# A change to a kernel

A Trainium2 kernel in raw Bass. Each change is traced through the code before it is run; then its result is given, and at the end why.

## The inputs

From the reference program:

~~~python
kernel_name = 'mk_seq_postln_d1_jaxref_r8_73ab13'
~~~

The reference program's inputs, by name, type and shape:

~~~text
L0_attn_x: float32 [2, 1024, 256]
L0_attn_qkv: float32 [256, 768]
L0_attn_o_proj: float32 [256, 256]
L0_attn_gamma: float32 [256]
L0_attn_beta: float32 [256]
L0_ffn_wq: float32 [256, 2048]
L0_ffn_bq: float32 [2048]
L0_ffn_wk: float32 [256, 2048]
L0_ffn_bk: float32 [2048]
L0_ffn_wv: float32 [256, 2048]
L0_ffn_bv: float32 [2048]
L0_ffn_wo: float32 [2048, 256]
L0_ffn_bo: float32 [256]
L0_ffn_ln1_w: float32 [256]
L0_ffn_ln1_b: float32 [256]
L0_ffn_ln2_w: float32 [256]
L0_ffn_ln2_b: float32 [256]
L0_ffn_w_gate: float32 [256, 4]
L0_ffn_we1: float32 [4, 256, 256]
L0_ffn_be1: float32 [4, 256]
L0_ffn_we2: float32 [4, 256, 256]
L0_ffn_be2: float32 [4, 256]
~~~

## The kernel

This version passes the check below. Parts that the changes do not touch are left out, as marked.

~~~python
from contextlib import ExitStack
import numpy as np
import concourse.bass as bass
from concourse import mybir
F32 = mybir.dt.float32
F32R = mybir.dt.float32r
BF16 = mybir.dt.bfloat16
ALU = mybir.AluOpType
ACT = mybir.ActivationFunctionType
AX = mybir.AxisListType
P = 128
BATCH, T, D = 2, 1024, 256
NT = T // P
KD = D // P
HEADS, HD = 16, 128
# ... lines 16 to 18 left out
CH = 512
NC = T // CH
TC = CH // P
MASKED = -1e30
S1_SCALE = 1.0 / 16.0
HEAD_SCALE = float(1.0 / np.sqrt(HD))
THETA = 10000.0
SECTIONS = ("S1", "PRO", "BODY", "LAST", "POST")
TG0 = [0, 1, 2, 3, 4, 6, 8, 10]
TG = [[i + 1] if i < 4 else [4, i - 3] for i in range(NT)]
NTG = 12
KEYS = [[(0, 256)], [(0, 256)], [(0, 384)], [(0, 512)],
# ... lines 31 to 39 stand in the diff
def _attention_uses(h, fills, ends):
    pv = lambda c: [("pv", x, c) for x in ((0, 1) if h is None else (h,))]
    wo = lambda c: [("wo", h, c, g) for g in range(2)]
    uses = []
    for i in range(NT):
        if i == TC:
            uses += pv(0)
        if i == TC + 1:
# ... lines 48 to 63 stand in the diff
class Count:
    def __init__(self, sem, s1=0, pro=0, body=0, last=0, post=0, step=1, lead=0):
        self.sem, self.body, self.step, self.lead = sem, body, step, lead
        n = dict(zip(SECTIONS, (s1, pro, body * (PAIRS - 1), last, post)))
        self.first = {s: sum(n[x] for x in SECTIONS[:k]) for k, s in enumerate(SECTIONS)}
        self.batch = sum(n.values())
    def at(self, w, n):
        passed = self.lead + self.first[w.section] + n + 1
        assert passed > 0
        return w.base(self.batch * self.step, self.body * self.step) + passed * self.step
class Where:
    def __init__(self, eng, b, section, it=0):
        self.eng, self.b, self.section, self.it, self.known = eng, b, section, it, {}
    def base(self, batch, turn):
        if (batch, turn) not in self.known:
            turns = self.it * turn if self.section == "BODY" else 0
            self.known[batch, turn] = self.eng.snap(self.b * batch + turns)
        return self.known[batch, turn]
    def place(self, use):
        return SHARED[self.section].index(use)
def build(nc, A):
    with ExitStack() as ctx:
# ... lines 86 to 109 left out
        stage = sb("stage", [P, NT, D])
        rows = sb("rows", [P, NT, D])
        acc = sb("acc", [P, NT, D])
# ... lines 113 to 119 left out
        v_hi = sb("v_hi", [P, NT, D], F32R)
# ... lines 121 to 164 left out
        x_ld = counted("x_ld", s1=2, step=16)
# ... lines 166 to 181 left out
        v_w = counted("v_w", lead=1, s1=1, pro=1, body=1)
# ... lines 183 to 186 left out
        s1_lo = counted("s1_lo", s1=8)
        qb_done = counted("qb_done", pro=6, body=8, last=2)
# ... lines 189 to 196 left out
        qk_lo_done = counted("qk_lo_done", pro=6, body=8, last=2)
        def slot_of(w, n):
            return (QK_SLOT0[w.section] + n) % QK_SLOTS
        def group_of(w, n):
            return QK["BODY" if n < 0 else w.section][n]
# ... lines 202 to 205 left out
        v_staged = counted("v_staged", s1=4, pro=4, body=4)
        v_hi_done = [counted("vA_hi", s1=2, pro=2, body=2), counted("vB_hi", s1=2, body=2, last=2)]
# ... lines 208 to 240 left out
        def _(sp):
            w_attn = A["L0_attn_qkv"]
            def first_loads():
                for dst, src in ((cos_t[:, :], A["rope_cos"]), (sin_t[:, :], A["rope_sin"])):
                    sp.dma_start(dst, src).then_inc(const_ld, 16)
                with nc.allow_non_contiguous_dma(reason="a few short vectors, once"):
                    for m, name in enumerate(("attn_gamma", "ffn_ln1_w", "ffn_ln2_w")):
                        sp.dma_start(ln_w[:, m, :], A["L0_" + name].rearrange("(k p) -> p k", p=P)).then_inc(const_ld, 16)
                    for m, name in enumerate(("attn_beta", "ffn_ln1_b", "ffn_ln2_b")):
                        sp.dma_start(ln_b[:, m, :], A["L0_" + name].rearrange("(k p) -> p k", p=P)).then_inc(const_ld, 16)
                    sp.dma_start(be1[:, :, :].rearrange("p e i -> p (e i)"),
                                 A["L0_ffn_be1"].rearrange("e (i p) -> p (e i)", p=P)).then_inc(const_ld, 16)
                    sp.dma_start(w_gate[:, :, :], A["L0_ffn_w_gate"].rearrange("(k p) e -> p k e", p=P)).then_inc(const_ld, 16)
                    sp.dma_start(bo[:, 0, :], A["L0_ffn_bo"].partition_broadcast(P)).then_inc(const_ld, 16)
            def at(offset):
                return offset if isinstance(offset, int) else sp.snap(offset)
            def load_qk(w, h, head):
                cols = bass.ds(at(head * HD), HD)
                sp.wait_ge(qk_w[h].sem, qk_w[h].at(w, -1))
                sp.dma_start(wqk_st[:, h, 0], A["L0_ffn_wq"][:, cols].rearrange("(k p) n -> p k n", p=P)).then_inc(qk_ld[h].sem, 16)
                sp.dma_start(wqk_st[:, h, 1], A["L0_ffn_wk"][:, cols].rearrange("(k p) n -> p k n", p=P)).then_inc(qk_ld[h].sem, 16)
                sp.dma_start(bqk_st[:, h, 0:1], A["L0_ffn_bq"][cols].unsqueeze(1)).then_inc(qk_ld[h].sem, 16)
                sp.dma_start(bqk_st[:, h, 1:2], A["L0_ffn_bk"][cols].unsqueeze(1)).then_inc(qk_ld[h].sem, 16)
            def load_v(w, pair):
                cols = bass.ds(at(pair * 2 * HD), 2 * HD)
                sp.wait_ge(v_staged.sem, v_staged.at(w, -1))
                sp.dma_start(wv_st[:, :, :], A["L0_ffn_wv"][:, cols].rearrange("(k p) n -> p k n", p=P)).then_inc(v_ld.sem, 16)
                sp.dma_start(bv[:, 0, :], A["L0_ffn_bv"][cols].partition_broadcast(P)).then_inc(v_ld.sem, 16)
            def load_wo(w, h, head):
                rows_ = bass.ds(at(head * HD), HD)
                sp.wait_ge(wo_w[h].sem, wo_w[h].at(w, -1))
                sp.dma_start(wo_st[:, h, :], A["L0_ffn_wo"][rows_, :]).then_inc(wo_ld[h].sem, 16)
            def swap(w, n):
                sp.wait_ge(qb_done.sem, qb_done.at(w, n))
                x = slot_of(w, n)
                half = HD // 2
                sp.dma_start(qs[0:half, x, :], qb[half:HD, x, :]).then_inc(swapped[x].sem, 16)
                sp.dma_start(qs[half:HD, x, :], qb[0:half, x, :]).then_inc(swapped[x].sem, 16)
            first_loads()
            sp.sem_inc(stored.sem, 16)
            with sp.Fori(0, BATCH) as b:
# ... lines 282 to 285 left out
                sp.dma_start(stage[:, :, :], x_rows).then_inc(x_ld.sem, 16)
                for h in range(2):
                    sp.wait_ge(qk_w[h].sem, qk_w[h].at(w, -1))
                    for j in range(2):
                        cols = slice(j * D + h * HD, j * D + (h + 1) * HD)
                        sp.dma_start(wqk_st[:, h, j], w_attn[:, cols].rearrange("(k p) n -> p k n", p=P)).then_inc(qk_ld[h].sem, 16)
                sp.wait_ge(v_w.sem, v_w.at(w, -1))
                sp.dma_start(wv_st[:, :, :], w_attn[:, 2 * D:3 * D].rearrange("(k p) n -> p k n", p=P)).then_inc(v_ld.sem, 16)
                for h in range(2):
                    sp.wait_ge(wo_w[h].sem, wo_w[h].at(w, -1))
                    sp.dma_start(wo_st[:, h, :], A["L0_attn_o_proj"][h * P:(h + 1) * P, :]).then_inc(wo_ld[h].sem, 16)
                sp.wait_ge(v_split[1].sem, v_split[1].at(w, 1))
                sp.dma_start(stage[:, :, :], x_rows).then_inc(x_ld.sem, 16)
# ... lines 299 to 321 left out
                sp.dma_start(stage[:, :, :].rearrange("p (e k) n -> p e k n", k=KD),
                             A["L0_ffn_we1"].rearrange("e (k p) n -> p e k n", p=P)).then_inc(we_ld.sem, 16)
                w = Where(sp, b, "POST")
                sp.wait_ge(we_lo.sem, we_lo.at(w, -1))
                sp.dma_start(stage[:, :, :].rearrange("p (e k) n -> p e k n", k=KD),
                             A["L0_ffn_we2"].rearrange("e (k p) n -> p e k n", p=P)).then_inc(we_ld.sem, 16)
                sp.wait_ge(rope_done.sem, rope_done.at(w, -1))
                sp.dma_start(be2[:, :, :], A["L0_ffn_be2"].partition_broadcast(P)).then_inc(be2_ld.sem, 16)
# ... lines 330 to 334 left out
        def _(pool):
# ... lines 336 to 363 left out
            def low_v_weights(w):
                pool.wait_ge(v_w_hi.sem, v_w_hi.at(w, 0))
                flat = "p k n -> p (k n)"
                pool.tensor_tensor(wv_lo[:, :, :].rearrange(flat), wv_st[:, :, :].rearrange(flat),
                                   wv_hi[:, :, :].rearrange(flat).bitcast(F32), ALU.subtract).then_inc(v_w.sem, 1)
            def low_wo(w, h):
                pool.wait_ge(wo_w_hi[h].sem, wo_w_hi[h].at(w, 0))
                pool.tensor_tensor(wo_lo[:, h], wo_st[:, h], wo_hi[:, h].bitcast(F32), ALU.subtract).then_inc(wo_w[h].sem, 1)
            def low_values(w, h):
                for c in range(NC):
                    pool.wait_ge(v_hi_done[h].sem, v_hi_done[h].at(w, c))
                    tiles, cols = slice(TC * c, TC * (c + 1)), slice(h * HD, (h + 1) * HD)
                    pool.tensor_tensor(v_lo[:, tiles, cols], stage[:, tiles, cols], v_hi[:, tiles, cols].bitcast(F32),
                                       ALU.subtract).then_inc(v_split[h].sem, 1)
# ... lines 378 to 384 stand in the diff
                h, g = group_of(w, n)
                pool.wait_ge(qk_hi_done.sem, qk_hi_done.at(w, n))
                hi, lo = ((q_hi, q_lo), (k_hi, k_lo))[g // 2]
# ... lines 388 to 399 stand in the diff
                hi = (q_hi, k_hi)[n]
                pool.tensor_tensor(lo[:, :, :].rearrange("p h n -> p (h n)"), stage[:, :, :].rearrange("p t n -> p (t n)"),
                                   hi[:, :, :].rearrange("p h n -> p (h n)").bitcast(F32),
                                   ALU.subtract).then_inc(we_lo.sem, 1)
            for count in (*qk_w, v_w, *wo_w, we_lo):
                pool.sem_inc(count.sem, count.lead)
            with pool.Fori(0, BATCH) as b:
                w = Where(pool, b, "S1")
# ... lines 408 to 410 left out
                low_v_weights(w)
                low_wo(w, 0)
                low_wo(w, 1)
                low_values(w, 0)
                low_values(w, 1)
                w = Where(pool, b, "PRO")
                scale_biases(w, 0, 3)
                low_qk_weights(w, 0)
                low_v_weights(w)
                scale_biases(w, 1, 3)
                low_qk_weights(w, 1)
# ... lines 422 to 460 stand in the diff
                low_expert(w, 1)
                for n in range(16):
                    pool.wait_ge(mid_hi.sem, mid_hi.at(w, n))
# ... lines 464 to 467 left out
        def _(act):
# ... lines 469 to 480 left out
            def add_bias(w, n):
                h, g = group_of(w, n)
                act.wait_ge(qk_mm.sem, qk_mm.at(w, n))
                if w.section != "PRO" or n >= QK_SLOTS:
                    act.wait_ge(qk_lo_done.sem, qk_lo_done.at(w, n - QK_SLOTS))
                j = g // 2
                act.activation(qb[:, slot_of(w, n), :], ps_m[:, w.place(("qk", h, g)) % 2, :], ACT.Identity,
                               bias=bqk[:, h, j:j + 1], scale=(HEAD_SCALE, 1.0)[j]).then_inc(qb_done.sem, 1)
            def high_qk(w, n):
                h, g = group_of(w, n)
                act.wait_ge(rope_done.sem, rope_done.at(w, n))
                hi = (q_hi, k_hi)[g // 2]
                act.activation(hi[:, h, g % 2 * CH:(g % 2 + 1) * CH], qb[:, slot_of(w, n), :],
                               ACT.Copy).then_inc(qk_hi_done.sem, 1)
            def high_qk_weights(w, h, last_dma, use):
                act.wait_ge(qk_ld[h].sem, qk_ld[h].at(w, last_dma))
                act.wait_ge(qk_mm.sem, qk_mm.at(w, use))
                flat = "p j k n -> p (j k n)"
                act.activation(wqk_hi[:, h].rearrange(flat), wqk_st[:, h].rearrange(flat),
                               ACT.Copy).then_inc(qk_w_hi[h].sem, 1)
            def high_v_weights(w, last_dma):
                act.wait_ge(v_ld.sem, v_ld.at(w, last_dma))
                act.wait_ge(v_mm.sem, v_mm.at(w, -1))
                flat = "p k n -> p (k n)"
                act.activation(wv_hi[:, :, :].rearrange(flat), wv_st[:, :, :].rearrange(flat),
                               ACT.Copy).then_inc(v_w_hi.sem, 1)
            def high_wo(w, h, use):
# ... lines 508 to 519 stand in the diff
                    act.wait_ge(t_mm.sem, t_mm.at(w, (n - i) // 8 * NTG + TG0[i - 1] - 1))
                elif w.section != "S1":
                    act.wait_ge(t_mm.sem, t_mm.at(w, (n - i) // 8 * NTG - (1 if i else 3)))
# ... lines 523 to 525 left out
            def high_p(w, t0, i):
                for j, size in enumerate(TG[i]):
                    n = t0 + TG0[i] + j
                    act.wait_ge(t_mm.sem, t_mm.at(w, n))
                    first = 4 * j + (4 if i < 4 else 0)
                    act.activation(pT_hi[:, first:first + size, i % 4 * P:(i % 4 + 1) * P],
                                   ps_t[:, n % 2, 0:size * P].rearrange("p (j q) -> p j q", q=P),
                                   ACT.Copy).then_inc(t_hi.sem, 1)
# ... lines 534 to 540 stand in the diff
                    elif ahead:
                        exponent(w, n0 + NT, 0, 1 - a)
                    if i == TC:
                        for j, (h, use) in enumerate(outs):
                            high_o(w, pv0 + j, h, ("pv", use, 0))
                    high_p(w, t0, i)
                    for other in others.get(i, ()):
# ... lines 548 to 553 stand in the diff
                    add_bias(w, n)
            def high_expert(w, n):
                act.wait_ge(we_ld.sem, we_ld.at(w, 0))
# ... lines 557 to 559 left out
                act.activation(hi[:, :, :].rearrange("p h n -> p (h n)"), stage[:, :, :].rearrange("p t n -> p (t n)"),
                               ACT.Copy).then_inc(we_hi.sem, 1)
            with act.Fori(0, BATCH) as b:
                w = Where(act, b, "S1")
                high_qk_weights(w, 0, 1, -1)
                high_qk_weights(w, 1, 1, -1)
                high_v_weights(w, 0)
                high_wo(w, 0, -1)
                high_wo(w, 1, -1)
# ... lines 569 to 620 stand in the diff
                act.wait_ge(gate_in.sem, gate_in.at(w, 0))
                act.activation(prob4[:, :, :], logit[:, :, :], ACT.Exp).then_inc(gate_exp.sem, 1)
                act.wait_ge(gate_in.sem, gate_in.at(w, 1))
# ... lines 624 to 632 left out
        def _(dve):
# ... lines 634 to 660 left out
            def low_qk_s1(w, n):
                dve.wait_ge(s1_hi.sem, s1_hi.at(w, n))
                hi, lo = ((q_hi, q_lo), (k_hi, k_lo))[n % 4 // 2]
                cols = slice(n % 2 * CH, (n % 2 + 1) * CH)
                dve.scalar_tensor_tensor(lo[:, n // 4, cols], ps_m[:, n % 2, :], S1_SCALE if n % 4 < 2 else 1.0,
                                         hi[:, n // 4, cols].bitcast(F32), ALU.mult,
                                         ALU.subtract).then_inc(s1_lo.sem, 1)
            def stage_values(w, g):
                dve.wait_ge(v_mm.sem, v_mm.at(w, g))
                src = ps_m[:, w.place(("v", g)) % 2, :].rearrange("p (t n) -> p t n", n=D)
                dst = stage[:, 2 * g:2 * g + 2, :]
                if w.section == "S1":
                    dve.tensor_copy(dst, src).then_inc(v_staged.sem, 1)
# ... lines 674 to 680 stand in the diff
                dve.wait_ge(cos_done.sem, cos_done.at(w, n))
                dve.tensor_tensor(qb[:, x, :], qb[:, x, :], qs[:, x, :], ALU.add).then_inc(rope_done.sem, 1)
            def row_max(w, n, i, a):
                dve.wait_ge(s_mm.sem, s_mm.at(w, n))
                k = (i + 1) * P
                dve.tensor_reduce(nmax[:, a, i:i + 1], ps_s[:, :, :].rearrange("p a n -> p (a n)")[:, i % 2 * T:i % 2 * T + k],
                                  AX.X, ALU.max, negate=True).then_inc(max_done.sem, 1)
            def low_p(w, t0, i):
                for j, size in enumerate(TG[i]):
                    n = t0 + TG0[i] + j
                    dve.wait_ge(t_hi.sem, t_hi.at(w, n))
                    first = 4 * j + (4 if i < 4 else 0)
                    part = (slice(None), slice(first, first + size), slice(i % 4 * P, (i % 4 + 1) * P))
                    dve.tensor_tensor(pT_lo[part], ps_t[:, n % 2, 0:size * P].rearrange("p (j q) -> p j q", q=P),
                                      pT_hi[part].bitcast(F32), ALU.subtract).then_inc(t_lo.sem, 1)
            def low_o(w, n, h, use):
                dve.wait_ge(o_hi.sem, o_hi.at(w, n))
                dve.tensor_tensor(oT_lo[:, h, :], ps_m[:, w.place(use) % 2, :], oT_hi[:, h, :].bitcast(F32),
                                  ALU.subtract).then_inc(o_lo.sem, 1)
            def accumulate(w, a, c, wo0, r0, use, base):
                dve.wait_ge(exp_done.sem, exp_done.at(w, (r0 // 2) * NT + TC * c + TC - 1))
                dve.reciprocal(rinv[:, a, TC * c:TC * (c + 1)], rsum[:, a, TC * c:TC * (c + 1)]).then_inc(rinv_done.sem, 1)
                dve.wait_ge(rinv_done.sem, rinv_done.at(w, r0 + c))
                for g in range(2):
                    n = wo0 + 2 * c + g
                    dve.wait_ge(wo_mm.sem, wo_mm.at(w, n))
                    if w.section != "S1":
                        dve.wait_ge(acc_done.sem, acc_done.at(w, n - 4))
                    for t in range(2):
                        tile = TC * c + 2 * g + t
                        last = dve.scalar_tensor_tensor(
                            acc[:, tile, :], ps_m[:, w.place(("wo", use, c, g)) % 2, t * D:(t + 1) * D],
                            rinv[:, a, tile:tile + 1], base[:, tile, :], ALU.mult, ALU.add)
                    last.then_inc(acc_done.sem, 1)
            def attention(w, a, n0, t0, pv0, wo0, r0, outs, use, ropes, values, base, ahead):
                for i in range(NT):
                    if i + 2 < NT:
                        row_max(w, n0 + i + 2, i + 2, a)
                    elif ahead:
                        row_max(w, n0 + i + 2, i + 2 - NT, 1 - a)
                    if i == TC:
                        for j, h in enumerate(outs):
                            low_o(w, pv0 + j, h, ("pv", h, 0))
                    if i == TC + 1:
                        accumulate(w, a, 0, wo0, r0, use, base)
                    low_p(w, t0, i)
                    if i in ropes:
                        rotate(w, ropes[i])
                    if i in values:
                        if values[i] == 0:
                            dve.wait_ge(v_split[1].sem, v_split[1].at(w, 1))
                        stage_values(w, values[i])
                for j, h in enumerate(outs):
                    low_o(w, pv0 + len(outs) + j, h, ("pv", h, 1))
                accumulate(w, a, 1, wo0, r0, use, base)
# ... lines 736 to 777 left out
            def mix(w, u):
                c, e = u // EXPERTS, u % EXPERTS
                for g in range(2):
# ... lines 781 to 784 left out
                    for t in range(2):
                        tile = TC * c + 2 * g + t
                        last = dve.scalar_tensor_tensor(acc[:, tile, :], ps_s[:, n % 4, t * D:(t + 1) * D],
                                                        comb[:, tile, e:e + 1], acc[:, tile, :], ALU.mult, ALU.add)
                    last.then_inc(mixed.sem, 1)
                dve.wait_ge(mixed.sem, mixed.at(w, 2 * u + 1))
                for t in range(TC):
                    tile = TC * c + t
                    last = dve.scalar_tensor_tensor(acc[:, tile, :], be2[:, e, :], comb[:, tile, e:e + 1],
                                                    acc[:, tile, :], ALU.mult, ALU.add)
                last.then_inc(bias2.sem, 1)
            with dve.Fori(0, BATCH) as b:
                w = Where(dve, b, "S1")
                dve.wait_ge(x_ld.sem, x_ld.at(w, 0))
                dve.wait_ge(stored.sem, stored.at(w, -1))
                norm(w, 0, stage, rows)
# ... lines 801 to 810 stand in the diff
                dve.wait_ge(acc_done.sem, acc_done.at(w, -1))
                dve.tensor_tensor(acc[:, :, :], acc[:, :, :], stage[:, :, :], ALU.add).then_inc(added.sem, 1)
                dve.wait_ge(added.sem, added.at(w, 0))
                norm(w, 0, acc, x1)
                dve.wait_ge(norm_rows.sem, norm_rows.at(w, 7))
# ... lines 816 to 836 stand in the diff
                norm(w, 0, acc, rows)
                split_norm(w)
                dve.wait_ge(gate_mm.sem, gate_mm.at(w, 0))
                gating(w)
                dve.tensor_tensor(acc[:, :, :], acc[:, :, :], x1[:, :, :], ALU.add).then_inc(added.sem, 1)
# ... lines 842 to 851 left out
                norm(w, 1, acc, rows)
        @block.tensor
        def _(pe):
            pe.wait_ge(const_done, 3)
            pe.wait_ge(const_ld, 16 * SETUP_DMAS)
            def product(out, lhs, rhs, first, last):
                for k, (x, y) in enumerate(((0, 0), (0, 1), (1, 0))):
                    ins = pe.matmul(out, lhs[x], rhs[y], start=first and k == 0, stop=last and k == 2)
                return ins
            def norm_transpose(w, first_row):
                for u in range(4):
                    c, k = u // 2, u % 2
                    pe.wait_ge(norm_rows.sem, norm_rows.at(w, first_row + TC * (c + 1) - 1))
                    for t in range(TC):
                        last = pe.transpose(ps_s[:, u, t * P:(t + 1) * P], rows[:, TC * c + t, k * P:(k + 1) * P], ident[:, :])
                    last.then_inc(norm_T.sem, 1)
            def shared_bank(w, use):
                n = w.place(use)
                if n >= 2:
# ... lines 871 to 876 stand in the diff
                kind = SHARED[section][n][0]
                before = sum(u[0] == kind for u in SHARED[section][:n])
                if kind == "qk":
                    return (s1_lo if section == "S1" else qb_done), before
                return {"v": v_staged, "pv": o_lo, "wo": acc_done, "mid": gelu_done}[kind], before
            def project_qk(w, n):
                h, g = group_of(w, n)
                out = shared_bank(w, ("qk", h, g))
# ... lines 885 to 890 left out
            def project_v(w, g):
                out = shared_bank(w, ("v", g))
                for t in range(2):
                    rows_ = slice((2 * g + t) * P, (2 * g + t + 1) * P)
                    for k in range(KD):
                        last = product(out[:, t * D:(t + 1) * D], (hT_hi[:, k, rows_], hT_lo[:, k, rows_]),
                                       (wv_hi[:, k, :], wv_lo[:, k, :]), k == 0, k == KD - 1)
                last.then_inc(v_mm.sem, 1)
            def scores(w, n, i, halves):
                if w.section != "S1" or i >= 2:
                    pe.wait_ge(exp_done.sem, exp_done.at(w, n - 2))
                tile = slice(i * P, (i + 1) * P)
                for piece, (k0, width) in enumerate(KEYS[i]):
                    bank = ps_s[:, i % 2 * 2 + piece, :]
                    diagonal = k0 <= i * P < k0 + width
                    for m, h in enumerate(halves):
                        last = product(bank[:, 0:width], (q_hi[:, h, tile], q_lo[:, h, tile]),
                                       (k_hi[:, h, k0:k0 + width], k_lo[:, h, k0:k0 + width]),
                                       m == 0, m == len(halves) - 1 and not diagonal)
                    if diagonal:
                        last = pe.matmul(bank[:, i * P - k0:(i + 1) * P - k0], ident_bf[:, :], mask_bf[:, :],
                                         start=False, stop=True)
                last.then_inc(s_mm.sem, 1)
# ... lines 914 to 924 left out
            def outputs(w, c, h, t0):
                out = shared_bank(w, ("pv", h, c))
                pe.wait_ge(t_lo.sem, t_lo.at(w, t0 + (3, NTG - 1)[c]))
                tiles = TC * (c + 1)
                for j in range(tiles):
                    off = min(max(0, j - TC * c), 2) * P
                    slot = j + (4 if c == 0 else 0)
                    vals = slice(h * HD, (h + 1) * HD)
                    last = product(out[:, off:CH], (v_hi[:, j, vals], v_lo[:, j, vals]),
                                   (pT_hi[:, slot, off:CH], pT_lo[:, slot, off:CH]), j == 0, j == tiles - 1)
                last.then_inc(pv_mm.sem, 1)
            def out_project(w, c, halves, use, pv):
                for g in range(2):
                    out = shared_bank(w, ("wo", use, c, g))
                    if g == 0:
                        pe.wait_ge(o_lo.sem, o_lo.at(w, pv))
                    for t in range(2):
                        tile = slice((2 * g + t) * P, (2 * g + t + 1) * P)
                        for m, h in enumerate(halves):
# ... lines 944 to 952 stand in the diff
                        ahead(i + 2 - NT)
                    if i == TC:
                        v_ready(0)
                        for h in halves:
                            outputs(w, 0, h, t0)
                    if i == TC + 1:
                        wo_ready()
                        out_project(w, 0, halves, use, pv0 + np_ - 1)
                    transposes(w, n0 + i, t0, i)
                    for other in fill.get(i, ()):
                        other()
                for other in ends[:1]:
                    other()
                v_ready(1)
                for h in halves:
                    outputs(w, 1, h, t0)
                for other in ends[1:]:
                    other()
                out_project(w, 1, halves, use, pv0 + 2 * np_ - 1)
            for count in (v_mm, qk_mm, pv_mm, wo_mm):
                pe.sem_inc(count.sem, count.lead)
            with pe.Fori(0, BATCH) as b:
                w = Where(pe, b, "S1")
                norm_transpose(w, 0)
                pe.wait_ge(norm_lo.sem, norm_lo.at(w, 3))
                for n in range(8):
# ... lines 979 to 1012 stand in the diff
                            pe.wait_ge(ready.sem, ready.at(w, 0))
                        project_qk(w, n)
                    def values(g, ready=None):
                        if ready:
                            pe.wait_ge(ready.sem, ready.at(w, 0))
                        project_v(w, g)
                    fill_a = {0: [lambda: project(0)], 1: [lambda: project(1)]}
                    fill_b, ends_a, ends_b = {}, (), ()
                    if more:
                        for g, i in enumerate(V_STEPS["A"]):
                            fill_a[i] = [lambda g=g: values(g, None if g else v_w)]
                        ends_a = (lambda: project(2, qk_w[0]), lambda: project(3))
                        fill_b = {0: [lambda: project(4)], 1: [lambda: project(5)]}
                        for g, i in enumerate(V_STEPS["B"]):
# ... lines 1027 to 1041 stand in the diff
                    pair(Where(pe, b, "BODY", it), True)
                pair(Where(pe, b, "LAST"), False)
                w = Where(pe, b, "POST")
                norm_transpose(w, 0)
                pe.wait_ge(norm_lo.sem, norm_lo.at(w, 3))
                for t in range(NT):
                    for k in range(KD):
                        last = pe.matmul(ps_t[:, 0, t * EXPERTS:(t + 1) * EXPERTS],
                                         hf[:, k, t // TC, t % TC * P:(t % TC + 1) * P], w_gate[:, k, :],
# ... lines 1051 to 1108 left out
~~~

## The check

Each version is built for the chip and then run in the instruction-level simulator with its race detector on. The run must end, and the outputs must be finite and agree with the reference within bounds. A version can fail by a data race, a semaphore race, a deadlock, NaN or inf, wrong values, a read of memory that it has not written, or a refusal by the build. The simulator fills memory that was never written with NaN and refuses most reads of bytes that still belong to an earlier tile.

## Change 1, to the kernel above

~~~diff
--- before.py
+++ after.py
@@ -31,9 +31,9 @@
         [(0, 512), (512, 256)], [(0, 512), (512, 256)], [(0, 512), (512, 384)], [(0, 512), (512, 512)]]
 QK = {
     "S1": [(h, g) for h in range(2) for g in range(4)],
-    "PRO": [(0, 0), (0, 1), (0, 2), (0, 3), (1, 0), (1, 1)],
-    "BODY": [(1, 2), (1, 3), (0, 0), (0, 1), (0, 2), (0, 3), (1, 0), (1, 1)],
-    "LAST": [(1, 2), (1, 3)],
+    "PRO": [(0, 0), (0, 2), (0, 1), (0, 3), (1, 0), (1, 2)],
+    "BODY": [(1, 1), (1, 3), (0, 0), (0, 2), (0, 1), (0, 3), (1, 0), (1, 2)],
+    "LAST": [(1, 1), (1, 3)],
 }
 QK_SLOTS = 4
 QK_SLOT0 = {"PRO": 0, "BODY": len(QK["PRO"]) % QK_SLOTS, "LAST": len(QK["PRO"]) % QK_SLOTS}
@@ -48,16 +48,16 @@
             uses += wo(0)
         uses += fills.get(i, [])
     return uses + ends[:1] + pv(1) + ends[1:] + wo(1)
-FILL_B = {0: [("qk", 1, 2)], 1: [("qk", 1, 3)]}
-FILL_A = {0: [("qk", 0, 2)], 1: [("qk", 0, 3)]}
-V_STEPS = {"A": (5, 6), "B": (2, 3)}
+FILL_B = {0: [("qk", 1, 1)], 1: [("qk", 1, 3)]}
+FILL_A = {0: [("qk", 0, 1)], 1: [("qk", 0, 3)]}
+V_STEPS = {"A": (6, 7), "B": (3, 6)}
 SHARED = {
     "S1": [("qk", *x) for x in QK["S1"]] + [("v", g) for g in range(4)] + _attention_uses(None, {}, []),
-    "PRO": [("qk", *x) for x in QK["PRO"]] + [("v", g) for g in range(4)],
+    "PRO": [("qk", *x) for x in QK["PRO"][:4]] + [("v", g) for g in range(4)] + [("qk", *x) for x in QK["PRO"][4:]],
     "BODY": _attention_uses(0, {**FILL_B, **{i: [("v", g)] for g, i in enumerate(V_STEPS["A"])}},
-                            [("qk", 0, 0), ("qk", 0, 1)])
+                            [("qk", 0, 0), ("qk", 0, 2)])
     + _attention_uses(1, {**FILL_A, **{i: [("v", 2 + g)] for g, i in enumerate(V_STEPS["B"])}},
-                      [("qk", 1, 0), ("qk", 1, 1)]),
+                      [("qk", 1, 0), ("qk", 1, 2)]),
     "LAST": _attention_uses(0, FILL_B, []) + _attention_uses(1, {}, []),
     "POST": [("mid", n) for n in range(2 * 2 * EXPERTS)],
 }
@@ -378,7 +378,7 @@
             def rotate(w, n):
                 x = slot_of(w, n)
                 pool.wait_ge(swapped[x].sem, swapped[x].at(w, swap_event(w, n)))
-                c = n % 2
+                c = group_of(w, n)[1] % 2
                 pool.tensor_tensor(qs[:, x, :], qs[:, x, :], sin_t[:, c * CH:(c + 1) * CH],
                                    ALU.mult).then_inc(rot_done.sem, 1)
             def low_qk(w, n):
@@ -388,12 +388,6 @@
                 cols = slice(g % 2 * CH, (g % 2 + 1) * CH)
                 pool.tensor_tensor(lo[:, h, cols], qb[:, slot_of(w, n), :], hi[:, h, cols].bitcast(F32),
                                    ALU.subtract).then_inc(qk_lo_done.sem, 1)
-            def rope(w, groups):
-                for k, n in enumerate(groups):
-                    rotate(w, n)
-                    if k:
-                        low_qk(w, groups[k - 1])
-                low_qk(w, groups[-1])
             def low_expert(w, n):
                 pool.wait_ge(we_hi.sem, we_hi.at(w, 0))
                 lo = (q_lo, k_lo)[n]
@@ -422,39 +416,53 @@
                 norm_power(w, 0)
                 norm_power(w, 1)
                 low_wo(w, 0)
-                rope(w, (0, 1, 2, 3))
+                rotate(w, 0)
+                rotate(w, 1)
+                low_qk(w, 0)
+                rotate(w, 2)
+                low_qk(w, 1)
+                rotate(w, 3)
+                low_qk(w, 2)
                 low_values(w, 0)
+                low_qk(w, 3)
                 with pool.Fori(0, PAIRS - 1) as it:
                     w = Where(pool, b, "BODY", it)
                     rotate(w, -2)
+                    rotate(w, -1)
                     low_values(w, 1)
-                    rotate(w, -1)
+                    rotate(w, 0)
                     low_qk(w, -2)
-                    rotate(w, 0)
+                    rotate(w, 1)
                     low_qk(w, -1)
-                    rotate(w, 1)
+                    low_v_weights(w)
                     low_qk(w, 0)
-                    low_v_weights(w)
-                    low_qk(w, 1)
                     scale_biases(w, 0, 3)
                     low_qk_weights(w, 0)
                     low_wo(w, 1)
-                    rope(w, (2, 3, 4, 5))
+                    low_qk(w, 1)
+                    rotate(w, 2)
+                    rotate(w, 3)
+                    rotate(w, 4)
+                    low_qk(w, 2)
+                    rotate(w, 5)
+                    low_qk(w, 3)
+                    low_qk(w, 4)
                     scale_biases(w, 1, 3)
                     low_qk_weights(w, 1)
                     low_values(w, 0)
                     low_wo(w, 0)
+                    low_qk(w, 5)
                 w = Where(pool, b, "LAST")
                 rotate(w, -2)
+                rotate(w, -1)
                 low_values(w, 1)
-                rotate(w, -1)
+                rotate(w, 0)
                 low_qk(w, -2)
-                rotate(w, 0)
+                rotate(w, 1)
                 low_qk(w, -1)
-                rotate(w, 1)
                 low_qk(w, 0)
+                low_wo(w, 1)
                 low_qk(w, 1)
-                low_wo(w, 1)
                 low_expert(w, 0)
                 w = Where(pool, b, "POST")
                 norm_power(w, 0)
@@ -508,12 +516,11 @@
                 act.wait_ge(wo_ld[h].sem, wo_ld[h].at(w, 0))
                 act.wait_ge(wo_mm.sem, wo_mm.at(w, use))
                 act.activation(wo_hi[:, h], wo_st[:, h], ACT.Copy).then_inc(wo_w_hi[h].sem, 1)
-            def high_values(w, h, staged, used):
+            def high_values(w, h, c, staged, used):
                 act.wait_ge(pv_mm.sem, pv_mm.at(w, used))
-                for c in range(NC):
-                    act.wait_ge(v_staged.sem, v_staged.at(w, staged[c]))
-                    tiles, cols = slice(TC * c, TC * (c + 1)), slice(h * HD, (h + 1) * HD)
-                    act.activation(v_hi[:, tiles, cols], stage[:, tiles, cols], ACT.Copy).then_inc(v_hi_done[h].sem, 1)
+                act.wait_ge(v_staged.sem, v_staged.at(w, staged))
+                tiles, cols = slice(TC * c, TC * (c + 1)), slice(h * HD, (h + 1) * HD)
+                act.activation(v_hi[:, tiles, cols], stage[:, tiles, cols], ACT.Copy).then_inc(v_hi_done[h].sem, 1)
             def exponent(w, n, i, a):
                 act.wait_ge(max_done.sem, max_done.at(w, n))
                 if i >= 2:
@@ -534,7 +541,7 @@
             def high_o(w, n, h, use):
                 act.wait_ge(pv_mm.sem, pv_mm.at(w, n))
                 act.activation(oT_hi[:, h, :], ps_m[:, w.place(use) % 2, :], ACT.Copy).then_inc(o_hi.sem, 1)
-            def attention(w, a, n0, t0, pv0, outs, others, ends, ahead):
+            def attention(w, a, n0, t0, pv0, outs, others, ends, late, ahead):
                 for i in range(NT):
                     if i + 1 < NT:
                         exponent(w, n0 + i + 1, i + 1, a)
@@ -548,6 +555,8 @@
                         other()
                 for n in ends[:1]:
                     add_bias(w, n)
+                if late is not None:
+                    high_qk(w, late)
                 for j, (h, use) in enumerate(outs):
                     high_o(w, pv0 + len(outs) + j, h, ("pv", use, 1))
                 for n in ends[1:]:
@@ -569,52 +578,56 @@
                 norm_affine(w, 0)
                 for n in range(8):
                     high_qk_s1(w, n)
-                high_values(w, 0, (1, 3), -1)
-                high_values(w, 1, (1, 3), -1)
                 exponent(w, 0, 0, 0)
-                attention(w, 0, 0, 0, 0, [(0, 0), (1, 1)], {}, (), False)
+                values = {c: [lambda h=h, c=c: high_values(w, h, c, 2 * c + 1, -1) for h in range(2)] for c in range(NC)}
+                attention(w, 0, 0, 0, 0, [(0, 0), (1, 1)], values, (), None, False)
                 w = Where(act, b, "PRO")
                 high_qk_weights(w, 0, 3, -1)
                 high_v_weights(w, 1)
                 high_qk_weights(w, 1, 3, -1)
                 high_wo(w, 0, -1)
                 norm_affine(w, 1)
-                for n in range(6):
-                    add_bias(w, n)
-                    if 1 <= n <= 4:
-                        high_qk(w, n - 1)
-                high_values(w, 0, (1, 3), -1)
+                add_bias(w, 0)
+                for n in range(3):
+                    add_bias(w, n + 1)
+                    high_qk(w, n)
+                high_values(w, 0, 0, 1, -1)
+                high_values(w, 0, 1, 3, -1)
+                high_qk(w, 3)
                 exponent(w, 0, 0, 0)
+                add_bias(w, 4)
+                add_bias(w, 5)
                 def beside_a(w, more):
                     steps = {
-                        0: [lambda: add_bias(w, 0), lambda: high_values(w, 1, (-1, -1), -1)],
-                        1: [lambda: add_bias(w, 1), lambda: high_qk(w, -2)],
-                        2: [lambda: high_qk(w, -1)],
-                        3: [lambda: high_qk(w, 0)],
-                        4: [lambda: high_qk(w, 1)],
+                        0: [lambda: add_bias(w, 0), lambda: high_values(w, 1, 0, -1, -1)],
+                        1: [lambda: add_bias(w, 1), lambda: high_values(w, 1, 1, -1, -1)],
+                        2: [lambda: high_qk(w, -2)],
+                        3: [lambda: high_qk(w, -1)],
+                        4: [lambda: high_qk(w, 0)],
                         6: [lambda: high_wo(w, 1, -1)],
                     }
                     if more:
-                        steps[2].append(lambda: high_v_weights(w, 1))
+                        steps[3].append(lambda: high_v_weights(w, 1))
                         steps[5] = [lambda: high_qk_weights(w, 0, 3, -1)]
                     return steps
                 def beside_b(w):
                     return {
                         0: [lambda: add_bias(w, 4)],
-                        1: [lambda: add_bias(w, 5), lambda: high_qk(w, 2)],
-                        2: [lambda: high_qk(w, 3)],
-                        3: [lambda: high_qk(w, 4)],
-                        4: [lambda: high_qk(w, 5)],
-                        5: [lambda: high_values(w, 0, (3, 3), 1)],
-                        6: [lambda: high_qk_weights(w, 1, 3, 1), lambda: high_wo(w, 0, 3)],
+                        1: [lambda: add_bias(w, 5)],
+                        2: [lambda: high_qk(w, 2)],
+                        3: [lambda: high_qk(w, 3)],
+                        4: [lambda: high_qk(w, 4)],
+                        5: [lambda: high_qk_weights(w, 1, 3, 1)],
+                        6: [lambda: high_values(w, 0, 0, 1, 1)],
+                        7: [lambda: high_values(w, 0, 1, 3, 1), lambda: high_wo(w, 0, 3)],
                     }
                 with act.Fori(0, PAIRS - 1) as it:
                     w = Where(act, b, "BODY", it)
-                    attention(w, 0, 0, 0, 0, [(0, 0)], beside_a(w, True), (2, 3), True)
-                    attention(w, 1, 8, NTG, 2, [(1, 1)], beside_b(w), (6, 7), True)
+                    attention(w, 0, 0, 0, 0, [(0, 0)], beside_a(w, True), (2, 3), 1, True)
+                    attention(w, 1, 8, NTG, 2, [(1, 1)], beside_b(w), (6, 7), 5, True)
                 w = Where(act, b, "LAST")
-                attention(w, 0, 0, 0, 0, [(0, 0)], beside_a(w, False), (), True)
-                attention(w, 1, 8, NTG, 2, [(1, 1)], {}, (), False)
+                attention(w, 0, 0, 0, 0, [(0, 0)], beside_a(w, False), (), 1, True)
+                attention(w, 1, 8, NTG, 2, [(1, 1)], {}, (), None, False)
                 high_expert(w, 0)
                 w = Where(act, b, "POST")
                 norm_affine(w, 2)
@@ -674,7 +687,7 @@
                 else:
                     dve.tensor_tensor(dst, src, bv[:, :, :].to_broadcast([P, 2, D]), ALU.add).then_inc(v_staged.sem, 1)
             def rotate(w, n):
-                x, c = slot_of(w, n), n % 2
+                x, c = slot_of(w, n), group_of(w, n)[1] % 2
                 dve.wait_ge(rot_done.sem, rot_done.at(w, n))
                 dve.tensor_tensor(qb[:, x, :], qb[:, x, :], cos_t[:, c * CH:(c + 1) * CH],
                                   ALU.mult).then_inc(cos_done.sem, 1)
@@ -801,10 +814,10 @@
                 split_norm(w)
                 for n in range(8):
                     low_qk_s1(w, n)
+                row_max(w, 0, 0, 0)
+                row_max(w, 1, 1, 0)
                 for g in range(4):
                     stage_values(w, g)
-                row_max(w, 0, 0, 0)
-                row_max(w, 1, 1, 0)
                 dve.wait_ge(x_ld.sem, x_ld.at(w, 1))
                 attention(w, 0, 0, 0, 0, 0, 0, (0, 1), None, {}, {}, stage, False)
                 w = Where(dve, b, "PRO")
@@ -816,21 +829,25 @@
                 norm(w, 1, x1, rows)
                 dve.tensor_tensor(acc[:, :, :], x1[:, :, :], bo[:, :, :].to_broadcast([P, NT, D]), ALU.add).then_inc(added.sem, 1)
                 split_norm(w)
-                for g in range(4):
-                    rotate(w, g)
-                for g in range(4):
-                    stage_values(w, g)
+                rotate(w, 0)
+                rotate(w, 1)
+                stage_values(w, 0)
+                stage_values(w, 1)
+                rotate(w, 2)
+                stage_values(w, 2)
+                stage_values(w, 3)
+                rotate(w, 3)
                 dve.wait_ge(added.sem, added.at(w, 1))
                 row_max(w, 0, 0, 0)
                 row_max(w, 1, 1, 0)
                 with dve.Fori(0, PAIRS - 1) as it:
                     w = Where(dve, b, "BODY", it)
-                    attention(w, 0, 0, 0, 0, 0, 0, (0,), 0, {1: -2, 2: -1, 3: 0, 4: 1},
+                    attention(w, 0, 0, 0, 0, 0, 0, (0,), 0, {1: -2, 2: -1, 3: 0, 7: 1},
                               {i: g for g, i in enumerate(V_STEPS["A"])}, acc, True)
-                    attention(w, 1, 8, NTG, 2, 4, 2, (1,), 1, {1: 2, 2: 3, 3: 4, 4: 5},
+                    attention(w, 1, 8, NTG, 2, 4, 2, (1,), 1, {1: 2, 2: 3, 3: 4, 7: 5},
                               {i: 2 + g for g, i in enumerate(V_STEPS["B"])}, acc, True)
                 w = Where(dve, b, "LAST")
-                attention(w, 0, 0, 0, 0, 0, 0, (0,), 0, {1: -2, 2: -1, 3: 0, 4: 1}, {}, acc, True)
+                attention(w, 0, 0, 0, 0, 0, 0, (0,), 0, {1: -2, 2: -1, 3: 0, 7: 1}, {}, acc, True)
                 attention(w, 1, 8, NTG, 2, 4, 2, (1,), 1, {}, {}, acc, False)
                 w = Where(dve, b, "POST")
                 dve.wait_ge(acc_done.sem, acc_done.at(w, -1))
@@ -871,6 +888,7 @@
                     read, m = last_reader(w.section, n - 2)
                     pe.wait_ge(read.sem, read.at(w, m))
                 elif w.section in ("BODY", "LAST"):
+                    pe.wait_ge(qb_done.sem, qb_done.at(w, n - 2))
                     pe.wait_ge(acc_done.sem, acc_done.at(w, n - 2))
                 return ps_m[:, n % 2, :]
             def last_reader(section, n):
@@ -944,9 +962,11 @@
                             last = product(out[:, t * D:(t + 1) * D], (oT_hi[:, h, tile], oT_lo[:, h, tile]),
                                            (wo_hi[:, h, :], wo_lo[:, h, :]), m == 0, m == len(halves) - 1)
                     last.then_inc(wo_mm.sem, 1)
-            def attention(w, halves, use, n0, t0, pv0, fill, ends, ahead, v_ready, wo_ready):
+            def attention(w, halves, use, n0, t0, pv0, fill, ends, ahead, rest, v_ready, wo_ready):
                 np_ = len(halves)
                 for i in range(NT):
+                    if i + 2 == TC and rest is not None:
+                        pe.wait_ge(qk_lo_done.sem, qk_lo_done.at(w, rest))
                     if i + 2 < NT:
                         scores(w, n0 + i + 2, i + 2, halves)
                     elif ahead:
@@ -979,34 +999,34 @@
                     if n % 4 == 0:
                         pe.wait_ge(qk_w[n // 4].sem, qk_w[n // 4].at(w, 0))
                     project_qk(w, n)
+                pe.wait_ge(s1_lo.sem, s1_lo.at(w, 7))
+                scores(w, 0, 0, (0, 1))
+                scores(w, 1, 1, (0, 1))
                 pe.wait_ge(v_w.sem, v_w.at(w, 0))
                 for g in range(4):
                     project_v(w, g)
-                pe.wait_ge(s1_lo.sem, s1_lo.at(w, 7))
-                scores(w, 0, 0, (0, 1))
-                scores(w, 1, 1, (0, 1))
                 def s1_values(c):
                     for h in range(2):
                         pe.wait_ge(v_split[h].sem, v_split[h].at(w, c))
                 def s1_weights():
                     for h in range(2):
                         pe.wait_ge(wo_w[h].sem, wo_w[h].at(w, 0))
-                attention(w, (0, 1), None, 0, 0, 0, {}, (), None, s1_values, s1_weights)
+                attention(w, (0, 1), None, 0, 0, 0, {}, (), None, None, s1_values, s1_weights)
                 w = Where(pe, b, "PRO")
                 norm_transpose(w, 8)
                 pe.wait_ge(norm_lo.sem, norm_lo.at(w, 3))
                 pe.wait_ge(qk_w[0].sem, qk_w[0].at(w, 0))
                 for n in range(4):
                     project_qk(w, n)
+                pe.wait_ge(v_w.sem, v_w.at(w, 0))
+                for g in range(4):
+                    project_v(w, g)
+                pe.wait_ge(qk_lo_done.sem, qk_lo_done.at(w, 1))
+                scores(w, 0, 0, (0,))
+                scores(w, 1, 1, (0,))
                 pe.wait_ge(qk_w[1].sem, qk_w[1].at(w, 0))
                 for n in range(4, 6):
                     project_qk(w, n)
-                pe.wait_ge(v_w.sem, v_w.at(w, 0))
-                for g in range(4):
-                    project_v(w, g)
-                pe.wait_ge(qk_lo_done.sem, qk_lo_done.at(w, 3))
-                scores(w, 0, 0, (0,))
-                scores(w, 1, 1, (0,))
                 def pair(w, more):
                     def project(n, ready=None):
                         if ready:
@@ -1027,15 +1047,15 @@
                             fill_b[i] = [lambda g=g: values(2 + g)]
                         ends_b = (lambda: project(6, qk_w[1]), lambda: project(7))
                     def scores_b(i):
-                        pe.wait_ge(qk_lo_done.sem, qk_lo_done.at(w, 1))
+                        pe.wait_ge(qk_lo_done.sem, qk_lo_done.at(w, -1))
                         scores(w, 8 + i, i, (1,))
                     def scores_next(i):
-                        pe.wait_ge(qk_lo_done.sem, qk_lo_done.at(w, 5))
+                        pe.wait_ge(qk_lo_done.sem, qk_lo_done.at(w, 3))
                         scores(w, 16 + i, i, (0,))
-                    attention(w, (0,), 0, 0, 0, 0, fill_a, ends_a, scores_b,
+                    attention(w, (0,), 0, 0, 0, 0, fill_a, ends_a, scores_b, -3,
                               lambda c: pe.wait_ge(v_split[0].sem, v_split[0].at(w, c - 2)),
                               lambda: pe.wait_ge(wo_w[0].sem, wo_w[0].at(w, -1)))
-                    attention(w, (1,), 1, 8, NTG, 2, fill_b, ends_b, scores_next if more else None,
+                    attention(w, (1,), 1, 8, NTG, 2, fill_b, ends_b, scores_next if more else None, 1,
                               lambda c: pe.wait_ge(v_split[1].sem, v_split[1].at(w, c)),
                               lambda: pe.wait_ge(wo_w[1].sem, wo_w[1].at(w, 0)))
                 with pe.Fori(0, PAIRS - 1) as it:
~~~

### Trace

1. Hunks in diff order.
 - `QK`: group order becomes q0, k0, q1, k1 per head. It touches `qb`/`qs` slots and the `qk_*` counts.
 - `FILL_A/B`, `V_STEPS`, `SHARED`: new order of uses of the two `ps_m` banks.
 - Pool `rotate`: the half of `sin_t` now comes from the group. `rope` is removed.
 - Pool program: orders of `rotate`, `low_qk`, `low_values`, `low_wo` and `low_v_weights` in PRO, BODY and LAST.
 - ACT `high_values`: one chunk c per call. ACT `attention` gains `late`.
 - ACT S1: both `high_values` calls move into `others` of attention, c=0 at step 0 and c=1 at step 1. PRO, `beside_a` and `beside_b` are reordered.
 - DVE `rotate`: half of `cos_t` from the group. S1 `row_max` moves before `stage_values`; PRO is interleaved; rope steps become 1, 2, 3, 7.
 - PE: `shared_bank` adds a `qb_done` wait, `attention` adds `rest`, S1 and PRO scores are moved, and the waits in `scores_b` and `scores_next` change.

2. Do the groups and rope halves agree? `project(0)` gives BODY[0] = (1,1), which equals `FILL_B[0]`; `project(4)` gives (0,1), which equals `FILL_A[0]`. Ends 2, 3 are (0,0), (0,2), and ends 6, 7 are (1,0), (1,2). For n=-1, `group_of` reads BODY[-1] = (1,2), the same group as PRO[5]. Both rotates use `group_of(w, n)[1] % 2`, so PRO n=1, group (0,2), takes half 0 on both engines. These agree.

3. Bank order in BODY. Uses in A: qk(1,1) at 0, qk(1,3) at 1, pv c0 at 4, wo c0 at 5, v0 at 6, v1 at 7, then qk(0,0), pv c1, qk(0,2), wo c1. PE issues fills after the TC blocks, in that same order. In B, v2 at step 3 comes before pv(0) in both lists. For places 0 and 1 of the first BODY trip, the previous users are qk PRO 4 and 5; the new wait `qb_done.at(w, n - 2)` covers bias 4 and bias 5. On later trips the previous users are wo, covered by `acc_done.at(w, n - 2)`.

4. Do the scores read finished keys? In PRO, scores 0 and 1 read q tiles 0, 1 and keys 0..255, all chunk 0. `qk_lo_done.at(w, 1)` means groups (0,0) and (0,2) are done. At i=2 in A, before score 4, `rest=-3` names the (0,3) split: PRO index 3, or BODY index 5 of the previous trip. In B, `rest=1` names (1,3). `scores_b` waits on index -1, (1,2); `scores_next` waits on index 3, (0,2). The required chunks are ready each time.

5. Is an operand overwritten while read? ACT's `high_qk(2)` writes head 0 chunk 0 at B step 2. ACT has by then passed A's last exponent, whose `max_done` follows `s_mm` 7. The late calls 1 and 5 write chunk 1 of k, while the early next scores read only chunk 0. No overlap appears there.

6. The S1 `stage` buffer now needs tracing. PE runs `scores` 0 and 1 after `s1_lo.at(w, 7)`, then `project_v` 0..3. DVE runs `row_max` 0 and 1, then `stage_values` 0..3. ACT runs `exponent(w, 0, 0, 0)` and enters attention. Up to here each wait has its producer ahead: `max_done` 0 and 1 come from the moved row maxima, and `v_mm` from the projections.

7. What does DVE do next? After the four `stage_values` it executes `dve.wait_ge(x_ld.sem, x_ld.at(w, 1))`, then attention. Only inside that attention, at i=0, does it call `row_max(w, n0 + i + 2, ...)`, i.e. maximum 2. `x_ld` has `s1=2, step=16`, so in batch 0 `at(w, 1)` is 32 and needs both loads of `stage`.

8. Who issues the second load? SP, after `sp.wait_ge(v_split[1].sem, v_split[1].at(w, 1))`. The count declaration is left out, but `v_split` is not among the counts for which Pool adds a lead. Its increments come from `low_values(w, 1)`, one per chunk, and index 1 is the second. The c=1 increment therefore needs Pool's wait `v_hi_done[1].at(w, 1)`. `vB_hi` has no lead and `s1=2`, so that value is 2.

9. Where does ACT give the second `vB_hi` increment? In S1, `values` is `{c: [... high_values(w, h, c, 2 * c + 1, -1) ...]}`, so key 1 holds c=1. ACT attention by hand:
 - i=0: `exponent(w, 1, 1, 0)` waits on maximum 1, present. `high_p(w, 0, 0)` waits on PE's transpose of tile 0. Then c=0 for both heads, waiting `v_staged` index 1, present. `vA_hi` = 1, `vB_hi` = 1.
 - i=1: first `exponent(w, n0 + i + 1, i + 1, a)` = `exponent(w, 2, 2, 0)`, whose first line is `act.wait_ge(max_done.sem, max_done.at(w, n))` with n=2. Only afterwards come `high_p` and the c=1 entries.

10. Question: can anything else supply maximum 2? `max_done` is incremented at the end of `row_max`, called before attention only for 0 and 1. The third is behind DVE's `x_ld` wait. The circle: DVE waits for the second `x_ld`; SP waits for `v_split[1]` = 2; Pool waits for `vB_hi` = 2 (earlier still, inside `low_values(w, 0)` it waits for `vA_hi` = 2); ACT must pass `exponent` 2, which waits for DVE's row maximum 2. Each queue issues in its own order, so none can step over its wait.

11. Was this circle closed by the old placement? Formerly ACT ran both `high_values` calls before exponent 0, with no need of any maximum beyond the values staged. The second split could then finish before DVE's wait. Moving c=1 behind exponent 2 adds the missing edge. PE cannot help: it can compute score 2 after exponent 0, yet DVE never reaches its reduction.

12. Remaining places, briefly. In PRO, DVE stages v0 and v1 after rope 0 and 1; ACT's bias 3 precedes `high_qk(2)`, so banks for v0 and v1 come free and rope 2 follows. The values of head 0 and `high_qk(3)` then complete. In BODY, DVE's step 6 wait on `v_split[1]` follows ACT's steps 0 and 1, which need maxima up to 2, already given by DVE's step 0. That circle is absent there because no reload wait stands before attention. Chunked `high_values` keeps the same dtypes and engine. These do not matter to the first failure.

13. Weighing. No earlier race or illegal operand shows in the printed lines. The cycle DVE → SP → Pool → ACT → DVE in S1 of batch 0 depends on no timing. Forecast: the run stops in the first batch's S1 attention with all four queues waiting.

Verdict before the run: it deadlocks (chance of passing: 2 in 100).

### Result

The version deadlocked.

~~~text
DeadlockException: Deadlock detected!
simulate(): machine quiescent with 34 timeline(s) still parked — deadlock:
  core 0 I-100: parked on SemWait { wait: SyncWait { sync_type: semaphore, id: 144, ant_name: Some("vB_split"), wait_mode: sem_ge_reg, wait_value: None, wait_reg: Some("SP_tmp_97") }, receive_overhead_ns: 0 }
  core 0 I-1833: parked on SemWait { wait: SyncWait { sync_type: semaphore, id: 102, ant_name: Some("x_ld"), wait_mode: sem_ge_reg, wait_value: None, wait_reg: Some("DVE_tmp_1829") }, receive_overhead_ns: 11 }
  core 0 I-3346: parked on SemWait { wait: SyncWait { sync_type: semaphore, id: 147, ant_name: Some("exp_done"), wait_mode: sem_ge_reg, wait_value: None, wait_reg: Some("PE_tmp_3343") }, receive_overhead_ns: 29 }
  core 0 I-362: parked on SemWait { wait: SyncWait { sync_type: semaphore, id: 141, ant_name: Some("vA_hi"), wait_mode: sem_ge_reg, wait_value: None, wait_reg: Some("Pool_tmp_359") }, receive_overhead_ns: 35 }
  core 0 I-364: p
~~~

## Trying a fix

Steps 7 to 10 found it: `I-100` on `vB_split` is SP before the second load, `I-1833` on `x_ld` is DVE, `I-362` on `vA_hi` is Pool, and `I-3346` on `exp_done` is PE, likely behind `exponent`; the cut text hides the rest. Chunk 1 must precede exponent 2, so it belongs at step 0.

~~~diff
--- before.py
+++ after.py
@@ -580,5 +580,5 @@
                     high_qk_s1(w, n)
                 exponent(w, 0, 0, 0)
-                values = {c: [lambda h=h, c=c: high_values(w, h, c, 2 * c + 1, -1) for h in range(2)] for c in range(NC)}
+                values = {0: [lambda h=h, c=c: high_values(w, h, c, 2 * c + 1, -1) for c in range(NC) for h in range(2)]}
                 attention(w, 0, 0, 0, 0, [(0, 0), (1, 1)], values, (), None, False)
                 w = Where(act, b, "PRO")
~~~

At step 0 ACT needs maxima 0 and 1, transpose 0 and `v_staged` index 3, all obtainable before DVE's `x_ld` wait. Pool then finishes both splits, SP reloads `stage`, and maximum 2 follows. The order per head and the counts stay unchanged. The remaining risk is a fault in PRO or BODY that the stop hid, where left-out SP swaps and loads meet the new order; the printed waits there show no circle. Chance of passing: 85 in 100.

The patched version passed the check.

The run confirms that the placement at step 0 ends the deadlock and that the check finds no fault in PRO or BODY behind it; the patched version was not run on a chip. It cures the fault and keeps the rest of the change, giving up chunk 1's place beside step 1. "Chunk 1 must precede exponent 2" holds only while DVE's `x_ld` wait stands before attention; `stage` is first needed as `base` in `accumulate`. "likely behind `exponent`" rests on the code.

## Why change 1 failed

The rule comes from the code: a blocked wait holds up the later instructions of its queue, so work that a reload waits for must not stand behind an instruction that needs something which another engine supplies only after its own wait for that reload. Exponents 0 and 1 need maxima that DVE supplies before its wait, so the work may stand behind them; exponent 2 needs one from after it. In the passing kernel both `high_values` calls came before `exponent(w, 0, 0, 0)`, so the same DVE wait could be met. A chip would hang too (not run); the Trainium skill's "Debugging Trainium Hangs" names unsatisfiable semaphore waits as a cause.

The trace in hindsight. The forecast was right. Steps 7 to 10 decided it. Step 10 also placed Pool's stop earlier, in `low_values(w, 0)`, which the message confirms. PE's wait lies outside the circle. The printed part of the message does not show ACT's wait, so that link rests on the code. The declaration of `v_split` was left out, as step 8 said. The patched version passes, which agrees with the closings in steps 2 to 5 and 12 as far as the simulator checks them.

To carry over. When split work moves into a later loop on one engine, follow every buffer reload that waits for that work, and check whether anything that the engine must wait for ahead of that work is supplied only after a wait for the reload, directly or through other engines.
